# A change to a kernel

A Trainium2 kernel in raw Bass. Each change is traced through the code before it is run; then its result is given, and at the end why.

## The inputs

The reference program's inputs, by name, type and shape:

~~~text
x: float32 [16, 128, 256]
ctx_1024: float32 [16, 128, 256]
mask_SxS2_fk0: float32 [128, 128]
mask_BxS2_bf0: bool [16, 128]
L0_attn_W_in: float32 [256, 512]
L0_attn_conv_w: float32 [256, 1, 3]
L0_attn_W_B: float32 [256, 16]
L0_attn_W_C: float32 [256, 16]
L0_attn_W_delta: float32 [256, 256]
L0_attn_delta_base: float32 [256]
L0_attn_W_tau: float32 [256, 256]
L0_attn_A_log: float32 [256, 16]
L0_attn_W_out: float32 [256, 256]
L0_xattn_Wq: float32 [256, 256]
L0_xattn_bq: float32 [256]
L0_xattn_Wk: float32 [256, 256]
L0_xattn_bk: float32 [256]
L0_xattn_Wv: float32 [256, 256]
L0_xattn_bv: float32 [256]
L0_xattn_Wo: float32 [256, 256]
L0_xattn_bo: float32 [256]
L0_ffn_gate_w: float32 [256, 4]
L0_ffn_gate_b: float32 [4]
L0_ffn_sw1: float32 [2, 256, 1024]
L0_ffn_sb1: float32 [2, 1024]
L0_ffn_sw2: float32 [2, 1024, 256]
L0_ffn_sb2: float32 [2, 256]
L0_ffn_rw1: float32 [4, 256, 1024]
L0_ffn_rb1: float32 [4, 1024]
L0_ffn_rw2: float32 [4, 1024, 256]
L0_ffn_rb2: float32 [4, 256]
L1_attn_Wq: float32 [256, 512]
L1_attn_Wkv: float32 [256, 1024]
L1_attn_Wo: float32 [512, 256]
L1_xattn_W_q: float32 [256, 256]
L1_xattn_b_q: float32 [256]
L1_xattn_W_k: float32 [256, 256]
L1_xattn_b_k: float32 [256]
L1_xattn_W_v: float32 [256, 256]
L1_xattn_b_v: float32 [256]
L1_xattn_W_o: float32 [256, 256]
L1_xattn_b_o: float32 [256]
L1_ffn_Wr: float32 [8, 256]
L1_ffn_br: float32 [8]
L1_ffn_W1: float32 [8, 1024, 256]
L1_ffn_b1: float32 [8, 1024]
L1_ffn_W2: float32 [8, 256, 1024]
L1_ffn_b2: float32 [8, 256]
L1_ffn_gamma: float32 [256]
L1_ffn_beta: float32 [256]
~~~

## The kernel

This version passes the check below. Parts that the changes do not touch are left out, as marked.

~~~python
from contextlib import ExitStack
import numpy as np
import concourse.bass as bass
from concourse import mybir
ALU = mybir.AluOpType
ACT = mybir.ActivationFunctionType
AX = mybir.AxisListType
F32 = mybir.dt.float32
F32R = mybir.dt.float32r
U8 = mybir.dt.uint8
P = 128
BATCH, SEQ, DM = 16, 128, 256
TILES = BATCH
KT = DM // P
GB = 4
GROUPS = TILES // GB
GT = GB * SEQ
# ... lines 18 to 20 left out
        self.engine, self.sem = engine, sem
# ... lines 22 to 27 left out
        self.before, self.links = self.done, links
# ... lines 29 to 32 left out
class Core:
# ... lines 34 to 37 left out
    def stage_sems(self, prefix, names):
        return {n: self.nc.alloc_semaphore(prefix + n) for n in names.split()}
    def retire(self, sems):
        nc, handles = self.nc, list(sems.values())
        numbers = sorted(h.num for h in handles)
        with nc.Block() as block:
            @block.sync
            def _(sp):
                at = 0
                while at < len(numbers):
                    end = at
                    while end + 1 < len(numbers) and numbers[end + 1] == numbers[end] + 1:
                        end += 1
                    sp.sem_clear(range(numbers[at], numbers[end] + 1))
                    at = end + 1
# ... lines 53 to 56 left out
def product(nc, out, lhs, rhs, first, last, skip=False):
# ... lines 58 to 61 left out
def variance(core, dve, chain, variance_ready, tiles=slice(0, TILES)):
    nc, st = core.nc, core.stats[:, tiles, :]
    mean, var, diff = (core.ln[:, i, tiles] for i in range(3))
    nc.vector.tensor_tensor(diff, st[:, :, 1], st[:, :, 4], ALU.subtract)
    nc.vector.tensor_tensor(mean, st[:, :, 1], st[:, :, 4], ALU.add)
    chain.link(nc.vector.tensor_tensor(var, st[:, :, 2], st[:, :, 5], ALU.add))
    nc.vector.tensor_scalar(mean, mean, 0.5, None, ALU.mult)
    nc.vector.tensor_scalar(var, var, 1.0 / DM, LN_EPS, ALU.mult, ALU.add)
# ... lines 70 to 79 stand in the diff
def load(core, w):
    nc = core.nc
    x_in, st = core.sem("x_in"), core.stats
    ident_set = core.sem("ident_set")
    with nc.Block() as block:
        @block.sync
        def _(sp):
            sp.dma_start(core.x[:], w["x"]).then_inc(x_in, 16)
        @block.gpsimd
        def _(pool):
            nc.gpsimd.memset(core.minus_half[:], -0.5)
# ... lines 91 to 95 left out
        def _(dve):
            dve.wait_ge(x_in, 16)
            for t in range(TILES):
                nc.vector.bn_stats(st[:, t, :], core.x[:, t, :])
def state_space(core, w):
    nc, x, ident = core.nc, core.x, core.ident
    STATE = w["A_log"].shape[2]
# ... lines 103 to 106 left out
    with ExitStack() as ctx:
# ... lines 108 to 116 left out
        raw = [w_in, w_bc, w_delta, w_tau, w_out]
        split = [(sb(f"hi{i}", t.shape, F32R), sb(f"lo{i}", t.shape, F32R)) for i, t in enumerate(raw)]
        s_in, s_bc, s_delta, s_tau, s_out = split
# ... lines 120 to 128 left out
        padded = sb("padded", [P, KT, GB, PAD])
# ... lines 130 to 141 left out
        xn = y[:].rearrange("p k (b d) -> p (k b) d", d=DM)
# ... lines 143 to 151 left out
        names = ("w_loaded w_high w_low small_set pick_ready rate_exp rate_set variance_ready scale_ready "
                 "xn_ready xnt_moved xnt_high xnt_low xn_added z_ready z_taken conv_ready tanh_ready u_ready "
# ... lines 154 to 159 left out
        def run(engine, front, slot, close, chain=None, links=0):
# ... lines 161 to 175 left out
        with nc.Block() as block:
            @block.sync
            def _(sp):
                sp.dma_start(w_in, w["W_in"]).then_inc(s["w_loaded"], 16)
                sp.dma_start(conv[:], w["conv_w"]).then_inc(s["w_loaded"], 16)
                for r in range(2):
                    for j, name in enumerate(("W_B", "W_C")):
                        at = (2 * r + j) * STATE
                        sp.dma_start(w_bc[:, :, at:at + STATE],
                                     w[name]).then_inc(s["w_loaded"], 16)
                sp.dma_start(w_delta, w["W_delta"]).then_inc(s["w_loaded"], 16)
                sp.dma_start(w_tau, w["W_tau"]).then_inc(s["w_loaded"], 16)
                sp.dma_start(w_out, w["W_out"]).then_inc(s["w_loaded"], 16)
                sp.dma_start(base[:], w["delta_base"]).then_inc(s["w_loaded"], 16)
                sp.dma_start(a_log[:], w["A_log"]).then_inc(s["w_loaded"], 16)
            LOADS = 11
            @block.gpsimd
            def _(pool):
# ... lines 194 to 196 left out
                pool.wait_ge(s["small_set"], 3)
                for half in range(2):
                    at = pick[:]
                    nc.gpsimd.affine_select(out=at, in_=at, compare_op=ALU.not_equal, fill=1.0,
                                            base=-2 * STATE * half, pattern=[[-1, 2 * STATE]],
# ... lines 202 to 211 stand in the diff
                def front(g):
                    pool.wait_ge(s["xn_ready"], g + 1)
                    xg = x[:, bass.ds(g * GB, GB), :]
                    nc.gpsimd.tensor_tensor(xg, xg, xn, ALU.add).then_inc(s["xn_added"], 1)
                def weigh_c(i, parity):
# ... lines 217 to 244 left out
                        multiply(i + 1, 0)
                    if p or before:
                        weigh_c(i - 1, (p + 1) % 2)
                    if p == 3 and after:
                        front(g + 1)
# ... lines 250 to 257 stand in the diff
                        pe.wait_ge(s["x_updated"], g)
                    for k in range(KT):
                        for t in range(GB):
                            last = nc.tensor.transpose(ps_z[k][:, t * P:(t + 1) * P],
                                                       xn[:, t, k * P:(k + 1) * P], ident[:])
                        last.then_inc(s["xnt_moved"], 1)
                def project(g, half):
                    for m in range(KT):
# ... lines 266 to 269 left out
                        for k in range(KT):
                            cols = slice((KT * half + m) * P, (KT * half + m + 1) * P)
# ... lines 272 to 311 left out
                def project_out(g):
                    pe.wait_ge(s["y_low"], g + 1)
                    for t in range(GB):
                        for k in range(KT):
                            last = product(nc, ps_z[t // 2][:, (t % 2) * DM:(t % 2 + 1) * DM],
                                           [a[:, k, t * P:(t + 1) * P] for a in act],
                                           [a[:, k, :] for a in s_out], k == 0, k == KT - 1)
                        if t % 2:
# ... lines 320 to 325 stand in the diff
                    spread(g, 0, 0, s["b_taken"], s["b_spread"])
                def slot(g, p, before, after):
                    if p + 1 < PAIRS:
                        spread(g, p + 1, 0, s["b_taken"], s["b_spread"])
                    spread(g, p, 1, s["c_taken"], s["c_spread"])
# ... lines 331 to 352 left out
            def _(ac):
                ac.wait_ge(s["w_loaded"], 16 * LOADS)
                ac.wait_ge(s["small_set"], 1)
                for i, (t, (hi, lo)) in enumerate(zip(raw, split)):
                    nc.scalar.activation(hi[:], t, ACT.Copy).then_inc(s["w_high"], 1)
# ... lines 358 to 360 left out
                ac.wait_ge(s["rate_set"], 1)
                ac.wait_ge(s["w_low"], len(raw))
# ... lines 363 to 478 left out
                        tanh_gate(g + 1, False)
                    if p == 5 and after:
                        take_bc(g + 1)
                    if p == 6 and after:
                        log(g + 1)
# ... lines 484 to 493 stand in the diff
                nc.vector.tensor_scalar(conv[:], conv[:], 0.5, None, ALU.mult)
                dve.wait_ge(s["rate_exp"], 1)
                nc.vector.tensor_scalar(half_rate[:], rate[:], -0.5, None, ALU.mult)
                nc.vector.tensor_scalar(rate_kept[:], rate[:], -1.0, LEAST_A, ALU.mult, ALU.max)
                link(nc.vector.tensor_scalar(rate[:], rate[:], -1.0, None, ALU.mult))
                dve.sem_inc(s["rate_set"], 1)
                dve.sem_inc(s["outputs_added"], 2)
# ... lines 501 to 514 stand in the diff
                        nc.vector.tensor_tensor(xnt[1][:, k, :], ps_z[k][:], xnt[0][:, k, :].bitcast(F32),
                                                ALU.subtract).then_inc(s["xnt_low"], 1)
                def convolve(g):
                    dve.wait_ge(s["z_taken"], 4 * g + KT)
                    for j in range(3):
                        for c in range(KT):
# ... lines 521 to 534 left out
                def value_low(g):
                    dve.wait_ge(s["u_high"], g + 1)
                    nc.vector.tensor_tensor(act[1][:], u[:], act[0][:].bitcast(F32),
                                            ALU.subtract).then_inc(s["u_low"], 1)
                def z1_low(g):
                    for m in range(KT):
                        dve.wait_ge(s["z1_high"], KT * g + m + 1)
                        nc.vector.scalar_tensor_tensor(out=xnt[1][:, m, :], in0=ps_z[1 - m][:],
                                                       scalar=base[:, m:m + 1], in1=xnt[0][:, m, :].bitcast(F32),
                                                       op0=ALU.add, op1=ALU.subtract).then_inc(s["z1_low"], 1)
# ... lines 545 to 547 left out
                def log1p(g):
                    dve.wait_ge(s["one_plus_ready"], g + 1)
                    link(nc.vector.scalar_tensor_tensor(out=tanh_v[:], in0=half_v[:], scalar=-1.0, in1=tanh_v[:],
                                                        op0=ALU.add, op1=ALU.subtract))
                    dve.wait_ge(s["ln_ready"], g + 1)
                    for c in range(KT):
                        last = nc.vector.tensor_tensor(tanh_v[:, c, :].rearrange("p (b s) -> p b s", s=SEQ), inner[:, c],
                                                       tanh_v[:, c, :].rearrange("p (b s) -> p b s", s=SEQ),
                                                       ALU.subtract)
# ... lines 557 to 563 left out
                def bc_low(g):
                    dve.wait_ge(s["bc_high"], g + 1)
                    low = slice(2 * STATE, 4 * STATE)
                    nc.vector.tensor_tensor(bc[low, :], bc_sum[low, :], bc[low, :].bitcast(F32),
                                            ALU.subtract).then_inc(s["bc_low"], 1)
# ... lines 569 to 587 left out
                def result_low(g):
                    dve.wait_ge(s["y_high"], g + 1)
                    nc.vector.tensor_tensor(act[1][:], y[:], act[0][:].bitcast(F32),
                                            ALU.subtract).then_inc(s["y_low"], 1)
                def update(g):
                    for j in range(GB // 2):
                        dve.wait_ge(s["out_ready"], (GB // 2) * g + j + 1)
                        xg = x[:, bass.ds(g * GB + 2 * j, 2), :]
# ... lines 596 to 599 left out
                    for t in range(GB):
                        nc.vector.bn_stats(core.stats[:, bass.ds(g * GB + t, 1), :].squeeze(1),
                                           x[:, bass.ds(g * GB + t, 1), :].squeeze(1))
                def scan(i, parity):
# ... lines 604 to 609 left out
                    dve.wait_ge(s["outputs_added"], i + 1)
                    dve.wait_ge(s["input_ready"], 1 + i + 1)
                    for k in range(2):
                        for c in range(KT):
                            last = nc.vector.tensor_tensor_scan(h[:, parity, k, c], a[:, k, c], e[:, k, c], 0.0,
# ... lines 615 to 621 stand in the diff
                    value_low(g)
                    z1_low(g)
                    one_plus(g)
                    log1p(g)
                    start(g)
                    bc_low(g)
                    invert(g * PAIRS, 0, True)
                def slot(g, p, before, after):
                    i = g * PAIRS + p
                    if after:
                        if p == 3:
                            layer_norm(g + 1)
# ... lines 634 to 671 left out
def cross_attention(core, w, name, masked):
    nc, x, ident = core.nc, core.x, core.ident
    HEADS, HD = 16, DM // 16
# ... lines 675 to 679 left out
    UB = 2
# ... lines 681 to 685 left out
    with ExitStack() as ctx:
# ... lines 687 to 690 left out
        raw = [sb(n, [P, KT, DM]) for n in ("w_q", "w_k", "w_v", "w_o")]
        split = [(sb(f"hi{i}", t.shape, F32R), sb(f"lo{i}", t.shape, F32R)) for i, t in enumerate(raw)]
        s_q, s_k, s_v, s_o = split
# ... lines 694 to 698 left out
        if masked:
            padded = sb("padded", [P, TILES, SEQ], U8)
            causal = sb("causal", [P, SEQ])
            mask = sb("mask", [P, TILES, SEQ])
            keep = sb("keep", [P, TILES, SEQ])
        xn = sb("xn", [P, UB, DM])
# ... lines 705 to 719 left out
        names = ("w_loaded w_high w_low side_set variance_ready scale_ready cn_loaded cn_turned cn_high "
                 "cn_low k_ready k_taken v_ready v_taken xn_ready bias_added xn_turned xn_high xn_low q_ready q_scaled "
# ... lines 722 to 724 left out
        s = core.stage_sems(name + "_", names)
        LOADS = 9 + 2 * masked
        taken = s["scores_taken"] if masked else s["shift_ready"]
        def run(engine, front, step, chain=None, links=0):
# ... lines 729 to 747 left out
        with nc.Block() as block:
            @block.sync
            def _(sp):
                for t, n in zip(raw, ("Wq", "Wk", "Wv", "Wo")):
                    sp.dma_start(t[:], w[f"{name}_{n}"]).then_inc(s["w_loaded"], 16)
                sp.dma_start(b_q[:], w[f"{name}_bq"]).then_inc(s["w_loaded"], 16)
                sp.dma_start(b_k[:], w[f"{name}_bk"]).then_inc(s["w_loaded"], 16)
                sp.dma_start(b_v[:], w[f"{name}_bv"].partition_broadcast(P)).then_inc(s["w_loaded"], 16)
                sp.dma_start(b_o[:], w[f"{name}_bo"].partition_broadcast(P)).then_inc(s["w_loaded"], 16)
                sp.dma_start(side[:], w["side"]).then_inc(s["w_loaded"], 16)
                if masked:
                    sp.dma_start(padded[:], w["padding"].partition_broadcast(P)).then_inc(s["w_loaded"], 16)
                    sp.dma_start(causal[:], w["causal"]).then_inc(s["w_loaded"], 16)
                with sp.Fori(0, UNITS) as t:
                    sp.wait_ge(s["cn_turned"], t + 1)
                    sp.dma_start(context[:], w["context"][:, bass.ds(t * UB, UB), :]).then_inc(s["cn_loaded"], 16)
            @block.gpsimd
            def _(pool):
# ... lines 766 to 774 stand in the diff
                    nc.gpsimd.tensor_tensor(xu, xu, b_o[:].unsqueeze(1).to_broadcast([P, UB, DM]),
                                            ALU.add).then_inc(s["bias_added"], 1)
                def step(k, c):
                    n, t, _, there = at(k, c, 0)
                    if masked and there:
                        pool.wait_ge(s["scores_masked"], n + 1)
                        pool.wait_ge(s["probs_turned"], n + 1)
                        nc.gpsimd.tensor_tensor(shifted[:, c % ROWS], masked_s[:, c % 2],
                                                top[:, c % ROWS].unsqueeze(2).to_broadcast([P, 4, SEQ]),
                                                ALU.subtract).then_inc(s["shift_ready"], 1)
# ... lines 785 to 788 left out
            def _(pe):
# ... lines 790 to 795 left out
                def turn(t, first=False):
                    pe.wait_ge(s["cn_loaded"], 16 * t + 16)
                    pe.wait_ge(s["xn_ready"], t + 1)
# ... lines 799 to 801 left out
                    for bank, source, turned in ((ps_f[0], context, "cn_turned"), (ps_f[1], xn, "xn_turned")):
# ... lines 803 to 807 left out
                def project(t):
                    for bank, weights, source, low, ready in ((ps_f[0], s_k, cnt, "cn_low", "k_ready"),
                                                              (ps_f[1], s_q, xnt, "xn_low", "q_ready")):
                        pe.wait_ge(s[low], t + 1)
# ... lines 812 to 825 left out
                def front(t):
                    turn(t, True)
                    pe.wait_ge(s["w_low"], len(raw))
                    project(t)
                    project_v(t)
                def step(k, c):
                    n, t, _, there = at(k, c, 0)
                    if there:
                        r, cols = c % ROWS, slice(c // ROWS % UB * SEQ, (c // ROWS % UB + 1) * SEQ)
# ... lines 835 to 893 left out
            def _(ac):
                ac.wait_ge(s["w_loaded"], 16 * LOADS)
                for i, (t, (hi, lo)) in enumerate(zip(raw, split)):
                    nc.scalar.activation(hi[:], t[:], ACT.Copy).then_inc(s["w_high"], 1)
# ... lines 898 to 900 left out
                def turned_high(t):
                    for bank, parts, turned, high in ((ps_f[0], cnt, "cn_turned", "cn_high"),
                                                      (ps_f[1], xnt, "xn_turned", "xn_high")):
                        ac.wait_ge(s[turned], t + 1 + (parts is cnt))
                        nc.scalar.activation(parts[0][:].rearrange("p k t -> p (k t)"), bank[:],
                                             ACT.Copy).then_inc(s[high], 1)
# ... lines 907 to 954 left out
            def _(dve):
                chain = Chain(dve, s["chain"])
                link = chain.link
                variance(core, dve, chain, s["variance_ready"])
# ... lines 959 to 963 left out
                def layer_norm(t):
                    for b in range(UB):
                        last = nc.vector.tensor_scalar(xn[:, b, :], x[:, bass.ds(t * UB + b, 1), :].squeeze(1),
                                                       core.ln[:, 0, bass.ds(t * UB + b, 1)],
                                                       core.ln[:, 3, bass.ds(t * UB + b, 1)],
                                                       ALU.subtract, ALU.mult)
                    last.then_inc(s["xn_ready"], 1)
                def turned_low(t):
                    for bank, (high, low), ready, done in ((ps_f[0], cnt, "cn_high", "cn_low"),
                                                           (ps_f[1], xnt, "xn_high", "xn_low")):
                        dve.wait_ge(s[ready], t + 1)
                        nc.vector.tensor_tensor(low[:].rearrange("p k t -> p (k t)"), bank[:],
                                                high[:].rearrange("p k t -> p (k t)").bitcast(F32),
                                                ALU.subtract).then_inc(s[done], 1)
                def take_k(t, i):
                    dve.wait_ge(s["k_ready"], t + 1)
                    kept = keep[:, bass.ds(t * UB, UB), :].rearrange("p b t -> p (b t)")
# ... lines 981 to 992 left out
                    for b in range(UB):
                        last = nc.vector.tensor_tensor(
                            v[:, i, b, :, 0:HD], ps_f[0][:, b * DM:(b + 1) * DM].rearrange("p (h d) -> p h d", d=HD),
                            b_v[:].rearrange("p (h d) -> p h d", d=HD), ALU.add)
                    last.then_inc(s["v_taken"], 1)
# ... lines 998 to 1004 stand in the diff
                        nc.vector.tensor_scalar(keep[:], padded[:], -1.0, 1.0, ALU.mult, ALU.add)
                        nc.vector.tensor_scalar(mask[:], padded[:], NEG, None, ALU.mult).then_inc(s["mask_ready"], 1)
                        dve.wait_ge(s["mask_ready"], 1)
                        nc.vector.tensor_tensor(mask[:], mask[:], causal[:].unsqueeze(1).to_broadcast([P, TILES, SEQ]),
                                                ALU.add).then_inc(s["mask_ready"], 1)
# ... lines 1010 to 1014 left out
                def step(k, c):
                    n, t, b, there = at(k, c, 0)
                    if ahead(c, 3):
                        layer_norm(t + 1)
# ... lines 1019 to 1029 left out
                    if there:
# ... lines 1031 to 1033 left out
                        if masked:
                            dve.wait_ge(s["shift_ready"], n + 1)
                            mask_b = mask[:, bass.ds(b, 1), :].to_broadcast([P, 4, SEQ])
# ... lines 1037 to 1041 left out
                        else:
                            link(nc.vector.tensor_reduce(top[:, r], scores, AX.X, ALU.max))
                            dve.wait_ge(s["probs_turned"], n + 1)
                            nc.vector.tensor_tensor(shifted[:, r], scores,
                                                    top[:, r].unsqueeze(2).to_broadcast([P, 4, SEQ]),
                                                    ALU.subtract).then_inc(s["shift_ready"], 1)
                    if ends(c, PROJECT):
                        dve.wait_ge(s["mixed_high"], at(k, c, PROJECT)[2] + 1)
                        nc.vector.tensor_tensor(mixed_t[1][:], ps_p[:, 0:DM].rearrange("p (k t) -> p k t", k=KT),
                                                mixed_t[0][:].bitcast(F32), ALU.subtract).then_inc(s["mixed_low"], 1)
                    if ends(c, ADD):
                        _, u, e, _ = at(k, c, ADD)
                        xb = x[:, bass.ds(e, 1), :].squeeze(1)
# ... lines 1055 to 1058 left out
                        nc.vector.bn_stats(core.stats[:, bass.ds(e, 1), :].squeeze(1), xb)
# ... lines 1060 to 1068 left out
def experts(core, w, name, shared, routed, softmax_first, out=None):
# ... lines 1070 to 1072 left out
    FF = w[f"{name}_W1"].shape[3]
    FT = FF // P
    STEPS = 2 * GROUPS * FT
    UP, HID, RING = 3, 3, 4
    LAG = 3
    TOP = 2
    with ExitStack() as ctx:
# ... lines 1080 to 1084 left out
        logits_t = sb("logits_t", [routed, TILES * SEQ])
        b_r, b_1, b_2 = sb("b_r", [P, routed]), sb("b_1", [P, E, FT]), sb("b_2", [P, E, DM])
        before = sb("before", [P, routed, routed])
        raw = sb("raw_1", [P, KT, FF]), sb("raw_2", [P, FT, DM])
# ... lines 1089 to 1092 left out
        xnt = (sb("xnt_hi", [P, KT, TILES * SEQ], F32R), sb("xnt_lo", [P, KT, TILES * SEQ], F32R))
        y = sb("y", [P, TILES, DM]) if final else x
        normal = [y[:, g * GB:(g + 1) * GB, :] for g in range(GROUPS)] if final else \
            [sb(f"xn{g}", [P, GB, DM]) for g in range(2)] * 2
        hid = sb("hid", [P, HID, GT])
        hid_hi, hid_lo = sb("hid_hi", [P, RING, GT], F32R), sb("hid_lo", [P, RING, GT], F32R)
        gates = sb("gates", [P, TILES, E])
        score, excess = sb("score", [P, TILES, routed]), sb("excess", [P, TILES, routed])
        rank, best = sb("rank", [P, TILES, routed]), sb("best", [P, TILES])
        above, equal = (sb(n, [P, TILES, routed, routed]) for n in ("above", "equal"))
# ... lines 1103 to 1108 left out
        names = ("small_loaded w_loaded w_high w_split router_ready variance_ready scale_ready xn_ready xn_turned xn_high "
                 "xn_low columns_set logits_turned logits_copied logits_ready excess_ready exp_ready up_ready hid_ready hid_high hid_low down_done acc_taken variance2_ready scale2_ready "
                 "bias_copied x_updated beta_added stored chain")
        s = core.stage_sems(name + "_", names)
# ... lines 1113 to 1115 left out
        with nc.Block() as block:
            @block.sync
            def _(sp):
                sp.dma_start(w_r[:, :, 0:routed], w[f"{name}_Wr"]).then_inc(s["small_loaded"], 16)
                for t, n in ((b_1, "b1"), (before, "before")):
                    sp.dma_start(t[:], w[f"{name}_{n}"]).then_inc(s["small_loaded"], 16)
                for t, n in ((b_r, "br"), (b_2, "b2")) + (((gamma, "gamma"), (beta, "beta")) if final else ()):
                    sp.dma_start(t[:], w[f"{name}_{n}"].partition_broadcast(P)).then_inc(s["small_loaded"], 16)
                with sp.Fori(0, E) as e:
                    sp.wait_ge(s["w_split"], 2 * e + 2)
                    for t, n in zip(raw, ("W1", "W2")):
                        sp.dma_start(t[:], w[f"{name}_{n}"][bass.ds(e, 1)].squeeze(0)).then_inc(s["w_loaded"], 16)
                if final:
                    for g in range(GROUPS):
                        sp.wait_ge(s["x_updated"], g + 1)
                        sp.dma_start(out[:, g * GB:(g + 1) * GB, :],
                                     x[:, g * GB:(g + 1) * GB, :]).then_inc(s["stored"], 16)
                    sp.wait_ge(s["stored"], 16 * GROUPS)
            @block.gpsimd
            def _(pool):
# ... lines 1136 to 1138 left out
                inverse_deviation(core, pool, s["variance_ready"], s["scale_ready"])
# ... lines 1140 to 1143 left out
                nc.gpsimd.tensor_tensor(w_r_lo[:], w_r[:], w_r_hi[:].bitcast(F32),
                                        ALU.subtract).then_inc(s["router_ready"], 1)
                if shared:
                    nc.gpsimd.memset(gates[:, :, 0:shared], 1.0 / shared).then_inc(s["router_ready"], 1)
                with pool.Fori(0, PAIRS) as e2:
                    for j in range(2):
                        e = 2 * e2 + j
                        pool.wait_ge(s["w_loaded"], 32 * e + 32)
                        pool.wait_ge(s["down_done"], RING + GROUPS * FT * e)
                        for i, (t, (hi, lo)) in enumerate(zip(raw, (w_1[j], w_2[j]))):
                            nc.gpsimd.tensor_tensor(hi[:], t[:], zero[:].to_broadcast(t.shape),
                                                    ALU.add).then_inc(s["w_high"], 1)
                            pool.wait_ge(s["w_high"], 2 * e + i + 1)
                            nc.gpsimd.tensor_tensor(lo[:], t[:], hi[:].bitcast(F32),
                                                    ALU.subtract).then_inc(s["w_split"], 1)
                if final:
                    pool.wait_ge(s["xn_ready"], GROUPS)
                    nc.gpsimd.tensor_tensor(x[:], x[:], beta[:].unsqueeze(1).to_broadcast([P, TILES, DM]),
# ... lines 1162 to 1168 stand in the diff
                pe.wait_ge(s["router_ready"], 2 + bool(shared))
                def turn(g):
                    pe.wait_ge(s["xn_ready"], g + 1)
                    if g >= 2:
                        pe.wait_ge(s["xn_low"], KT * (g - 1))
                    for k in range(KT):
                        for t in range(GB):
                            last = nc.tensor.transpose(ps_x[g][k][:, t * P:(t + 1) * P],
                                                       normal[g][:, t, k * P:(k + 1) * P], ident[:])
                        last.then_inc(s["xn_turned"], 1)
                def route(g):
                    pe.wait_ge(s["xn_low"], KT * g + KT)
# ... lines 1181 to 1186 left out
                def turn_back(g):
                    pe.wait_ge(s["logits_copied"], g + 1)
                    for t in range(GB * g, GB * g + GB):
# ... lines 1190 to 1201 left out
                with pe.Fori(0, PAIRS) as e2:
                    for n in range(STEPS + LAG):
# ... lines 1204 to 1213 left out
                        if d >= 0:
# ... lines 1215 to 1220 left out
                            for t in range(GB):
# ... lines 1222 to 1227 left out
            def _(ac):
# ... lines 1229 to 1233 left out
                for g in range(GROUPS):
                    if g >= 2:
                        copy_logits(g - 2)
                    for k in range(KT):
                        ac.wait_ge(s["xn_turned"], KT * g + k + 1)
                        nc.scalar.activation(xnt[0][:, k, g * GT:(g + 1) * GT], ps_x[g][k][:],
                                             ACT.Copy).then_inc(s["xn_high"], 1)
# ... lines 1241 to 1247 left out
                with ac.Fori(0, PAIRS) as e2:
                    nc.scalar.activation(b_now[:], b_1[:, bass.ds(2 * e2, 2), :], ACT.Copy).then_inc(s["bias_copied"], 1)
# ... lines 1250 to 1265 left out
            def _(dve):
                chain = Chain(dve, s["chain"])
                link = chain.link
                variance(core, dve, chain, s["variance_ready"])
                dve.wait_ge(s["scale_ready"], 1)
                def layer_norm(g):
                    if not final and g >= 2:
                        dve.wait_ge(s["xn_turned"], KT * (g - 1))
                    for t in range(GB):
# ... lines 1275 to 1280 stand in the diff
                    for k in range(KT):
                        dve.wait_ge(s["xn_high"], KT * g + k + 1)
                        cols = slice(g * GT, (g + 1) * GT)
                        nc.vector.tensor_tensor(xnt[1][:, k, cols], ps_x[g][k][:], xnt[0][:, k, cols].bitcast(F32),
                                                ALU.subtract).then_inc(s["xn_low"], 1)
                dve.wait_ge(s["small_loaded"], 16 * SMALL)
                dve.wait_ge(s["logits_ready"], 1)
                wide = [P, TILES, routed]
                link(nc.vector.tensor_tensor(score[:], ps_r[:, 0:TILES * routed].rearrange("p (t e) -> p t e", e=routed),
                                             b_r[:].unsqueeze(1).to_broadcast(wide), ALU.add))
                link(nc.vector.tensor_reduce(best[:], score[:], AX.X, ALU.max))
                nc.vector.tensor_tensor(excess[:], score[:], best[:].unsqueeze(2).to_broadcast(wide),
                                        ALU.subtract).then_inc(s["excess_ready"], 1)
# ... lines 1294 to 1301 left out
                square = [P, TILES, routed, routed]
# ... lines 1303 to 1319 left out
                def two_experts(e2, finish):
                    for n in range(STEPS - FT + FIRST_ACC + 1):
                        if n < STEPS:
                            dve.wait_ge(s["hid_high"], HID + e2 * STEPS + n + 1)
                            nc.vector.tensor_tensor(hid_lo[:, n % RING, :], hid[:, n % HID, :],
                                                    hid_hi[:, n % RING, :].bitcast(F32),
                                                    ALU.subtract).then_inc(s["hid_low"], 1)
                        r, late = divmod(n + BIAS_LEAD - FIRST_ACC, FT)
                        if late == 0 and 0 <= r < STEPS // FT:
                            j, g, _ = group_of(r * FT)
                            for t in range(GB * g, GB * g + GB):
                                last = nc.vector.scalar_tensor_tensor(
                                    out=y[:, t, :], in0=b_2[:, bass.ds(2 * e2 + j, 1), :].squeeze(1),
                                    scalar=gates[:, t, bass.ds(2 * e2 + j, 1)], in1=y[:, t, :],
# ... lines 1334 to 1336 left out
                        if late == 0 and 0 <= r < STEPS // FT:
# ... lines 1338 to 1340 left out
                            for t in range(GB):
                                yt = y[:, g * GB + t, :]
                                last = nc.vector.scalar_tensor_tensor(
                                    out=yt, in0=ps_a[r % 2][t // 2][:, (t % 2) * DM:(t % 2 + 1) * DM],
                                    scalar=gates[:, g * GB + t, bass.ds(2 * e2 + j, 1)], in1=yt,
# ... lines 1346 to 1353 left out
                def statistics(g):
                    for t in range(g * GB, (g + 1) * GB):
                        last = nc.vector.bn_stats(core.stats[:, t, :], y[:, t, :])
                    if final:
                        link(last)
                        variance(core, dve, chain, s["variance2_ready"], slice(g * GB, (g + 1) * GB))
                def normalise_result(g):
                    dve.wait_ge(s["scale2_ready"], g + 1)
                    dve.wait_ge(s["beta_added"], 1)
                    for t in range(g * GB, (g + 1) * GB):
                        last = nc.vector.scalar_tensor_tensor(out=y[:, t, :], in0=y[:, t, :],
                                                              scalar=core.ln[:, 0, t:t + 1], in1=gamma[:],
                                                              op0=ALU.subtract, op1=ALU.mult)
                    link(last)
                    for t in range(g * GB, (g + 1) * GB):
                        last = nc.vector.scalar_tensor_tensor(out=x[:, t, :], in0=y[:, t, :],
                                                              scalar=core.ln[:, 3, t:t + 1], in1=x[:, t, :],
# ... lines 1371 to 1381 left out
def self_attention(core, w):
    nc, x, ident = core.nc, core.x, core.ident
    HEADS, HD = 8, 64
    INNER = HEADS * HD
    SIDES = P // HD
    JT = INNER // P
# ... lines 1388 to 1390 left out
    RING = 4
    with ExitStack() as ctx:
        def sb(n, shape, dt=F32):
            return ctx.enter_context(nc.sbuf_tensor(f"a_{n}", shape, dt))
        def ps(n):
            return ctx.enter_context(nc.psum_tensor(f"a_ps_{n}", [P, GT], F32))
        raw = [sb("w_q", [P, KT, INNER]), sb("w_kv", [P, KT, 2 * INNER]), sb("w_o", [P, JT, DM])]
        split = [(sb(f"hi{i}", t.shape, F32R), sb(f"lo{i}", t.shape, F32R)) for i, t in enumerate(raw)]
        s_q, s_kv, s_o = split
        minus_half = sb("minus_half", [P, 2 * HEADS])
        less_scale = sb("less_scale", [P, 1])
        xn = sb("xn", [P, RING, DM])
# ... lines 1403 to 1408 left out
        probs = sb("probs", [P, SIDES, JT * SEQ])
        inv_sum = sb("inv_sum", [P, SIDES, JT])
        mixed = sb("mixed", [P, INNER])
        mixed_t = (sb("mixed_hi", [P, JT, SEQ], F32R), sb("mixed_lo", [P, JT, SEQ], F32R))
        ps_q, ps_k = ps("q"), ps("k")
# ... lines 1414 to 1420 stand in the diff
        s = core.stage_sems("a_", names)
        FIRST, PEELED, LAST = -2, 1, TILES + 1
        LOOPS = (TILES - 4) // RING
        def turns(engine, step, chain=None, links=0):
            def plain(t):
                step(t, t % RING, lambda n: 0 <= t + n < TILES)
# ... lines 1427 to 1433 left out
                if chain:
                    chain.leave(LOOPS)
            for t in range(PEELED + LOOPS * RING, LAST):
                plain(t)
        with nc.Block() as block:
# ... lines 1439 to 1455 stand in the diff
                        pool.wait_ge(s["squares_summed"], t + 2)
                        n = norm[:, (at + 1) % RING, :]
                        nc.gpsimd.tensor_tensor(n, n, minus_half[:], ALU.pow).then_inc(s["norm_ready"], 1)
                    if on(2):
                        pool.wait_ge(s["q_copied"], t + 3)
                        pool.wait_ge(s["k_copied"], t + 3)
                        qk_at = qk[:, (at + 2) % RING]
                        nc.gpsimd.tensor_tensor(squares[:], qk_at, qk_at, ALU.mult).then_inc(s["squares_ready"], 1)
# ... lines 1464 to 1470 stand in the diff
                        pe.wait_ge(s["unit_ready"], t + 1)
                        if on(1):
                            pe.wait_ge(s["q_copied"], t + 2)
                            pe.wait_ge(s["k_copied"], t + 2)
                        for c in range(JT):
# ... lines 1476 to 1490 left out
                    if on(2):
                        pe.wait_ge(s["xn_ready"], t + 3)
                        if on(-1):
                            pe.wait_ge(s["x_updated"], t)
                        for k in range(KT):
                            last = nc.tensor.transpose(ps_x[:, k * P:(k + 1) * P],
                                                       xn[:, (at + 2) % RING, k * P:(k + 1) * P], ident[:])
                        last.then_inc(s["xn_turned"], 1)
                    if on(0):
                        pe.wait_ge(s["qt_ready"], t + 1)
                        pe.wait_ge(s["kt_ready"], t + 1)
                        for o in range(SIDES):
                            part = slice(o * HD, (o + 1) * HD)
                            for c in range(JT):
                                last = nc.tensor.matmul(ps_s[o][:, c * SEQ:(c + 1) * SEQ], k_t[part, c, :],
                                                        q_t[part, c, :], start=True, stop=True)
                            last.then_inc(s["scores_ready"], 1)
                    if on(2):
# ... lines 1509 to 1519 stand in the diff
                            for k in range(KT):
                                last = product(nc, bank[:], [a[:, k, :] for a in xnt], [a[:, k, :] for a in weights],
                                               k == 0, k == KT - 1)
                            last.then_inc(s[ready], 1)
                    if on(0):
                        for o in range(SIDES):
                            pe.wait_ge(s["probs_ready"], SIDES * t + o + 1)
                            for c in range(JT):
                                last = nc.tensor.matmul(ps_o[o][:, c * VW:(c + 1) * VW],
                                                        probs[:, o, c * SEQ:(c + 1) * SEQ],
                                                        v[:, at, SIDES * c + o, :], start=True, stop=True)
                        last.then_inc(s["heads_ready"], 1)
# ... lines 1532 to 1539 stand in the diff
                    if on(0):
                        ac.wait_ge(s["q_turned"], t + 1)
                        nc.scalar.activation(q_t[:].rearrange("p c t -> p (c t)"), ps_q[:],
                                             ACT.Copy).then_inc(s["qt_ready"], 1)
                    if on(-1):
                        ac.wait_ge(s["mixed_turned"], t)
                        nc.scalar.activation(mixed_t[0][:].rearrange("p c t -> p (c t)"), ps_v[:],
                                             ACT.Copy).then_inc(s["mixed_high"], 1)
                    if on(2):
                        ac.wait_ge(s["xn_turned"], t + 3)
                        nc.scalar.activation(xnt[0][:].rearrange("p k t -> p (k t)"), ps_x[:, 0:DM],
                                             ACT.Copy).then_inc(s["xn_high"], 1)
# ... lines 1552 to 1565 left out
            def _(dve):
                chain = Chain(dve, s["chain"])
                link = chain.link
                variance(core, dve, chain, s["variance_ready"])
                dve.wait_ge(s["consts_set"], 1)
                dve.wait_ge(s["scale_ready"], 1)
                def entry(a, j):
                    return a[:, bass.ds(j, 1), :].squeeze(1)
                def layer_norm(j, at):
                    nc.vector.tensor_scalar(xn[:, at % RING, :], entry(x, j), core.ln[:, 0, bass.ds(j, 1)],
# ... lines 1576 to 1581 stand in the diff
                        dve.wait_ge(s["k_turned"], t + 1)
                        nc.vector.tensor_copy(k_t[:].rearrange("p c t -> p (c t)"), ps_k[:]).then_inc(s["kt_ready"], 1)
                    if on(-1):
                        dve.wait_ge(s["mixed_high"], t)
                        nc.vector.tensor_tensor(mixed_t[1][:].rearrange("p c t -> p (c t)"), ps_v[:],
                                                mixed_t[0][:].rearrange("p c t -> p (c t)").bitcast(F32),
                                                ALU.subtract).then_inc(s["mixed_low"], 1)
                    if on(2):
                        dve.wait_ge(s["xn_high"], t + 3)
                        nc.vector.tensor_tensor(xnt[1][:].rearrange("p k t -> p (k t)"), ps_x[:, 0:DM],
                                                xnt[0][:].rearrange("p k t -> p (k t)").bitcast(F32),
                                                ALU.subtract).then_inc(s["xn_low"], 1)
# ... lines 1594 to 1599 left out
                    if on(3):
                        layer_norm(t + 3, at + 3)
# ... lines 1602 to 1684 left out
def decoder(nc, w, out):
    with ExitStack() as ctx:
        core = Core(nc, ctx)
        core.x = core.keep("x_stream", [P, TILES, DM])
        core.stats = core.keep("stats", [P, TILES, 6])
        core.ln = core.keep("ln", [P, 4, TILES])
        core.minus_half = core.keep("minus_half", [P, TILES])
        core.ident = core.keep("ident", [P, P])
# ... lines 1693 to 1714 left out
~~~

## The check

Each version is built for the chip and then run in the instruction-level simulator with its race detector on. The run must end, and the outputs must be finite and agree with the reference within bounds. A version can fail by a data race, a semaphore race, a deadlock, NaN or inf, wrong values, a read of memory that it has not written, or a refusal by the build. The simulator fills memory that was never written with NaN and refuses most reads of bytes that still belong to an earlier tile. The race detector takes semaphore waits and drains, with what follows from them, as order. Queue order serves between TensorE's matmuls and transposes, except in the row-tile case below; on another engine it does not order a compute instruction's write after an earlier compute instruction's read, whatever the distance. It also counts as data races, when nothing orders them, two engines on one PSUM bank and 32-partition quadrant, reads included; two matmuls from different row tiles of one tiling mode into one bank and quadrant; and two Pool instructions in which different Q7 cores both read or both write the same 16 partitions, the cores being counted from each operand's start partition. A wait on an engine's compute instruction covers its earlier compute instructions. Most reads of SBUF or PSUM bytes last written under another tensor's name are refused, padding included.

## Change 1, to the kernel above

~~~diff
--- before.py
+++ after.py
@@ -70,10 +70,15 @@
     chain.link(nc.vector.tensor_tensor(diff, diff, diff, ALU.mult))
     nc.vector.scalar_tensor_tensor(out=var, in0=diff, scalar=0.25, in1=var,
                                    op0=ALU.mult, op1=ALU.add).then_inc(variance_ready, 1)
-def inverse_deviation(core, pool, variance_ready, scale_ready, tiles=slice(0, TILES), count=1):
+def inverse_deviation(core, pool, variance_ready, scale_ready, parts=((0, GB), (GB, TILES)), count=1):
     pool.wait_ge(variance_ready, count)
-    core.nc.gpsimd.tensor_tensor(core.ln[:, 3, tiles], core.ln[:, 1, tiles], core.minus_half[:, tiles],
-                                 ALU.pow).then_inc(scale_ready, 1)
+    for start, end in parts:
+        core.nc.gpsimd.tensor_tensor(core.ln[:, 3, start:end], core.ln[:, 1, start:end],
+                                     core.minus_half[:, start:end], ALU.pow).then_inc(scale_ready, 1)
+def split_low(core, dve, raw, split, w_high, w_low):
+    for i, (whole, (high, low)) in enumerate(zip(raw, split)):
+        dve.wait_ge(w_high, i + 1)
+        core.nc.vector.tensor_tensor(low[:], whole, high[:].bitcast(F32), ALU.subtract).then_inc(w_low, 1)
 def normalise(core, out, tile):
     return core.nc.vector.tensor_scalar(out, core.x[:, tile, :], core.ln[:, 0, tile:tile + 1],
                                         core.ln[:, 3, tile:tile + 1], ALU.subtract, ALU.mult)
@@ -202,10 +207,6 @@
                                             channel_multiplier=1).then_inc(s["pick_ready"], 1)
                     pool.wait_ge(s["pick_ready"], half + 1)
                 inverse_deviation(core, pool, s["variance_ready"], s["scale_ready"])
-                pool.wait_ge(s["w_loaded"], 16 * LOADS)
-                for i, (t, (hi, lo)) in enumerate(zip(raw, split)):
-                    pool.wait_ge(s["w_high"], i + 1)
-                    nc.gpsimd.tensor_tensor(lo[:], t, hi[:].bitcast(F32), ALU.subtract).then_inc(s["w_low"], 1)
                 pool.sem_inc(s["weighing_b"], 4)
                 pool.sem_inc(s["weighted_b"], 4)
                 pool.sem_inc(s["weighted_c"], 2)
@@ -250,8 +251,6 @@
                 run(pool, front, slot, lambda: weigh_c(GROUPS * PAIRS - 1, 1))
             @block.tensor
             def _(pe):
-                pe.wait_ge(s["w_low"], len(raw))
-                pe.wait_ge(s["rate_set"], 1)
                 def turn(g, first):
                     pe.wait_ge(s["xn_ready"], g + 1)
                     if not first:
@@ -320,6 +319,8 @@
                             last.then_inc(s["out_ready"], 1)
                 def front(g):
                     turn(g, True)
+                    pe.wait_ge(s["w_low"], len(raw))
+                    pe.wait_ge(s["rate_set"], 1)
                     project(g, 0)
                     project(g, 1)
                     project_u(g)
@@ -484,10 +485,21 @@
                 run(ac, front, slot, lambda: result_high(GROUPS - 1), chain, KT)
             @block.vector
             def _(dve):
+                def layer_norm(g):
+                    for t in range(GB):
+                        last = nc.vector.tensor_scalar(xn[:, t, :], x[:, bass.ds(g * GB + t, 1), :].squeeze(1),
+                                                       core.ln[:, 0, bass.ds(g * GB + t, 1)],
+                                                       core.ln[:, 3, bass.ds(g * GB + t, 1)],
+                                                       ALU.subtract, ALU.mult)
+                    last.then_inc(s["xn_ready"], 1)
                 chain = Chain(dve, s["chain"])
                 link = chain.link
                 variance(core, dve, chain, s["variance_ready"])
+                dve.wait_ge(s["scale_ready"], 1)
+                layer_norm(0)
+                dve.wait_ge(s["scale_ready"], 2)
                 dve.wait_ge(s["w_loaded"], 16 * LOADS)
+                split_low(core, dve, raw, split, s["w_high"], s["w_low"])
                 dve.wait_ge(s["small_set"], 2)
                 dve.wait_ge(s["pick_ready"], 2)
                 nc.vector.tensor_copy(pick_r[:], pick[:])
@@ -501,14 +513,6 @@
                 dve.sem_inc(s["input_ready"], 1)
                 dve.sem_inc(s["state_ready"], 2)
                 dve.sem_inc(s["x_updated"], 1)
-                dve.wait_ge(s["scale_ready"], 1)
-                def layer_norm(g):
-                    for t in range(GB):
-                        last = nc.vector.tensor_scalar(xn[:, t, :], x[:, bass.ds(g * GB + t, 1), :].squeeze(1),
-                                                       core.ln[:, 0, bass.ds(g * GB + t, 1)],
-                                                       core.ln[:, 3, bass.ds(g * GB + t, 1)],
-                                                       ALU.subtract, ALU.mult)
-                    last.then_inc(s["xn_ready"], 1)
                 def turned_low(g):
                     for k in range(KT):
                         dve.wait_ge(s["xnt_high"], KT * g + k + 1)
@@ -615,7 +619,6 @@
                                                                 ALU.mult, ALU.add)
                     last.then_inc(s["state_ready"], 1)
                 def front(g):
-                    layer_norm(g)
                     turned_low(g)
                     convolve(g)
                     value(g)
@@ -766,9 +769,6 @@
                 nc.gpsimd.memset(v[:, :, :, :, HD:VW], 1.0).then_inc(s["ones_set"], 1)
                 inverse_deviation(core, pool, s["variance_ready"], s["scale_ready"])
                 pool.wait_ge(s["w_loaded"], 16 * LOADS)
-                for i, (t, (hi, lo)) in enumerate(zip(raw, split)):
-                    pool.wait_ge(s["w_high"], i + 1)
-                    nc.gpsimd.tensor_tensor(lo[:], t[:], hi[:].bitcast(F32), ALU.subtract).then_inc(s["w_low"], 1)
                 def front(t):
                     pool.wait_ge(s["xn_ready"], t + 1)
                     xu = x[:, bass.ds(t * UB, UB), :]
@@ -998,7 +998,9 @@
                 def front(t):
                     dve.wait_ge(s["scale_ready"], 1)
                     layer_norm(t)
+                    dve.wait_ge(s["scale_ready"], 2)
                     dve.wait_ge(s["w_loaded"], 16 * LOADS)
+                    split_low(core, dve, [t[:] for t in raw], split, s["w_high"], s["w_low"])
                     nc.vector.tensor_scalar(b_scaled[:], b_q[:], HD ** -0.5, None, ALU.mult).then_inc(s["side_set"], 1)
                     turned_low(t)
                     if masked:
@@ -1162,7 +1164,7 @@
                                             ALU.add).then_inc(s["beta_added"], 1)
                     for g in range(GROUPS):
                         inverse_deviation(core, pool, s["variance2_ready"], s["scale2_ready"],
-                                          slice(g * GB, (g + 1) * GB), g + 1)
+                                          ((g * GB, (g + 1) * GB),), g + 1)
             @block.tensor
             def _(pe):
                 pe.sem_inc(s["down_done"], RING + GROUPS * FT)
@@ -1275,6 +1277,7 @@
                         last = normalise(core, normal[g][:, t, :], GB * g + t)
                     last.then_inc(s["xn_ready"], 1)
                 layer_norm(0)
+                dve.wait_ge(s["scale_ready"], 2)
                 for g in range(GROUPS):
                     if g + 1 < GROUPS:
                         layer_norm(g + 1)
@@ -1414,7 +1417,7 @@
         ps_v = ps("v")
         ps_x = ps("x")
         ps_s, ps_o = ([ps(f"{n}{i}") for i in range(2)] for n in "so")
-        names = ("w_loaded w_high w_low consts_set variance_ready scale_ready xn_ready xn_turned xn_high xn_low "
+        names = ("Wq_loaded Wkv_loaded Wo_loaded w_high w_low consts_set variance_ready scale_ready xn_ready xn_turned xn_high xn_low "
                  "q_ready k_ready v_ready q_copied k_copied v_copied squares_ready squares_summed norm_ready unit_ready "
                  "q_turned k_turned qt_ready kt_ready scores_ready probs_ready heads_ready mixed_ready mixed_turned "
                  "mixed_high mixed_low out_ready x_updated chain")
@@ -1439,17 +1442,13 @@
             @block.sync
             def _(sp):
                 for t, n in zip(raw, ("Wq", "Wkv", "Wo")):
-                    sp.dma_start(t[:], w[f"a_{n}"]).then_inc(s["w_loaded"], 16)
+                    sp.dma_start(t[:], w[f"a_{n}"]).then_inc(s[f"{n}_loaded"], 16)
             @block.gpsimd
             def _(pool):
                 nc.gpsimd.memset(v[:, :, :, HD:VW], 1.0)
                 nc.gpsimd.memset(less_scale[:], -SCALE)
                 nc.gpsimd.memset(minus_half[:], -0.5).then_inc(s["consts_set"], 1)
                 inverse_deviation(core, pool, s["variance_ready"], s["scale_ready"])
-                pool.wait_ge(s["w_loaded"], 16 * len(raw))
-                for i, (t, (hi, lo)) in enumerate(zip(raw, split)):
-                    pool.wait_ge(s["w_high"], i + 1)
-                    nc.gpsimd.tensor_tensor(lo[:], t[:], hi[:].bitcast(F32), ALU.subtract).then_inc(s["w_low"], 1)
                 pool.wait_ge(s["consts_set"], 1)
                 def step(t, at, on):
                     if on(1):
@@ -1464,7 +1463,6 @@
                 turns(pool, step)
             @block.tensor
             def _(pe):
-                pe.wait_ge(s["w_low"], len(raw))
                 pe.wait_ge(s["consts_set"], 1)
                 def step(t, at, on):
                     if on(0):
@@ -1509,11 +1507,13 @@
                         pe.wait_ge(s["xn_low"], t + 3)
                     if on(-1):
                         pe.wait_ge(s["mixed_low"], t)
+                        pe.wait_ge(s["w_low"], 3)
                         for c in range(JT):
                             last = product(nc, ps_x[:, DM:2 * DM], [a[:, c, :] for a in mixed_t],
                                            [a[:, c, :] for a in s_o], c == 0, c == JT - 1)
                         last.then_inc(s["out_ready"], 1)
                     if on(2):
+                        pe.wait_ge(s["w_low"], 2)
                         for bank, weights, ready in ((ps_q, [a[:] for a in s_q], "q_ready"),
                                                      (ps_k, [a[:, :, 0:INNER] for a in s_kv], "k_ready"),
                                                      (ps_v, [a[:, :, INNER:] for a in s_kv], "v_ready")):
@@ -1532,8 +1532,8 @@
                 turns(pe, step)
             @block.scalar
             def _(ac):
-                ac.wait_ge(s["w_loaded"], 16 * len(raw))
-                for i, (t, (hi, lo)) in enumerate(zip(raw, split)):
+                for t, (hi, _), n in zip(raw, split, ("Wq", "Wkv", "Wo")):
+                    ac.wait_ge(s[f"{n}_loaded"], 16)
                     nc.scalar.activation(hi[:], t[:], ACT.Copy).then_inc(s["w_high"], 1)
                 nc.scalar.preload_act_table(ACT.Exp)
                 def step(t, at, on):
@@ -1576,6 +1576,8 @@
                                             core.ln[:, 3, bass.ds(j, 1)], ALU.subtract,
                                             ALU.mult).then_inc(s["xn_ready"], 1)
                 layer_norm(0, 0)
+                dve.wait_ge(s["scale_ready"], 2)
+                split_low(core, dve, [t[:] for t in raw], split, s["w_high"], s["w_low"])
                 dve.sem_inc(s["x_updated"], 1)
                 def step(t, at, on):
                     if on(0):
~~~

### Trace

1. Hunks in the diff's order.
   - `inverse_deviation`: `tiles` becomes `parts`, default (0,4) and (4,16), so `scale_ready` rises by one per part. A new `split_low` runs the low-half subtraction on Vector.
   - `state_space` Pool: the `w_loaded` wait and the five `lo` subtractions go.
   - `state_space` PE: the waits on `w_low` and `rate_set` move behind `turn(g, True)`.
   - `state_space` DVE: `layer_norm(0)` moves ahead of setup, `split_low` is added, and `front` loses `layer_norm(g)`.
   - `cross_attention`: the low halves move from Pool to DVE `front`.
   - `experts`: the second-variance call passes one part, and a wait for `scale_ready` 2 is added.
   - `self_attention`: three load semaphores replace one, PE waits for `w_low` 2 and 3 inside `step`, ACT waits per weight, and DVE does `split_low`.

2. `inverse_deviation`. Pool waits `variance_ready` >= 1, then writes `ln[:,3,0:4]` (count 1) and `ln[:,3,4:16]` (count 2). Could DVE read a scale before it exists? After count 1, `state_space` and `experts` read tiles 0 to 3, `cross_attention` reads tiles 0 and 1 if `t` is 0, and `self_attention` reads tile 0. All are inside the first part. Each stage then waits for 2 before any later tile. While DVE reads columns 0 to 3, Pool writes columns 4 to 15, so the bytes are disjoint. Both Pool operands start at partition 0, so each Q7 core keeps its own 16 partitions. Both increments come from Pool, whose queue the Trainium skill describes as strict FIFO (per Q7 core), and an instruction completes only when all eight cores are done. Count 1 therefore belongs to the first part.

3. The mean in `ln[:,0]` is a DVE write read by a later DVE instruction. It precedes the `var` instruction that raises `variance_ready`; Pool waits on that and DVE waits on Pool. The read-after-write is covered by `dve.wait_ge(s["scale_ready"], 1)`, not by queue order.

4. The final `experts` call passes `((g * GB, (g + 1) * GB),)`, a tuple holding one pair. The loop runs once and `scale2_ready` rises by one per g. `normalise_result` waits for g+1: 1 for g=0, 4 for g=3. The counts agree. The fifth argument is `parts` and the sixth is `count`, which matches the signature.

5. `split_low` operands. `whole` is F32 in SBUF, `high` is F32R viewed as F32, and `low` is F32R in SBUF. Vector already performs this form for `act[1]`. In `state_space` the entries of `raw` are used unsliced by ACT, so they are access patterns and are passed as such. The other two callers pass `t[:]`. Shapes follow `t.shape`. Every operand is legal.

6. Visibility of `whole` and `high`. DVE waits `w_high` i+1; ACT raised it after waiting for the load. In `self_attention` DVE has no direct wait on `Wq_loaded`, but ACT's `ac.wait_ge(s[f"{n}_loaded"], 16)` stands before the copy whose increment DVE waits for. The order follows through ACT. Each load semaphore has one DMA and is waited at its full 16, so no partial completions mix.

7. `state_space` deadlock question: DVE now waits for five `w_high` before it sets `rate_set`. ACT needs `w_loaded` 176 (11 DMAs) and `small_set` 1 for those copies; the printed waits before them need nothing from DVE. Pool reaches `inverse_deviation` through `small_set`, `pick_ready` and `variance_ready`, and DVE supplies the last one first. DVE then splits (`w_low` 5), takes `rate_exp` and raises `rate_set`. ACT waits for `rate_set`, then `w_low`; PE turns first, then waits for both. No cycle shows. Lines 194-196 and 358-360 are left out.

8. `xn` is a view of `y`. Is it written early over bytes still in use? No printed DVE setup instruction touches `y`. If `raw` shared `y`, the former kernel's `layer_norm(0)` would have had no printed wait on Pool's low-half reads: it waited `scale_ready`, raised before them, and `rate_exp`. The declarations in lines 108-116 are left out, so this is an inference and not a proof.

9. Raw weights that may sit in scratch: DVE now reads them, and queue order does not protect a later DVE write. The first DVE write after setup is `xnt[1]` in `turned_low`. It waits for `xnt_high`, which ACT raises only after its `ac.wait_ge(s["w_low"], len(raw))`. That count of 5 needs all five DVE subtractions complete. Later DVE writes follow this same wait. Setup writes go to `pick_r`, `conv`, `half_rate`, `rate_kept` and `rate`, separate names from the five weights.

10. Waits removed from Pool there: `w_loaded` 176 and `w_high` 1 to 5. Pool's printed next data work is `front`, which waits `xn_ready` and adds `xn` to `x`. Tiles 0 to 3 of `x` were read by `layer_norm(0)`, whose last instruction raises `xn_ready`. A wait on it covers the earlier three tiles. Pool's scan multiplications stand mostly in lines left out; the spread they consume comes after PE's waits for `w_low` and `rate_set`.

11. PE's early `turn(0, True)` reads `xn` after `xn_ready` 1 and `ident`, prepared in the load stage. It writes `ps_z`, and no printed setup work uses PSUM. `project` reads the splits only after `pe.wait_ge(s["w_low"], len(raw))`; `pick_r`, needed by `spread`, precedes `rate_set` through the DVE link. `xn_ready` still counts once per group: `layer_norm(0)` gives 1, and p==3 with g=0 gives 2. `layer_norm` contains no `link`, so chain counts do not move.

12. `cross_attention`. DVE `front`: `xn_ready` 1, `scale_ready` 2, all loads, `w_low` 1 to 4, then `turned_low`. PE `front` turns before waiting for `w_low` 4, and ACT's high copies wait only for loads. Pool keeps `pool.wait_ge(s["w_loaded"], 16 * LOADS)` ahead of its `b_o` read. The weights are own tensors. Nothing circular appears.

13. `self_attention`, t=-2: PE `on(2)` waits `xn_ready` 1, turns tile 0, waits `xn_low` 1 and `w_low` 2, then uses `s_q` and `s_kv`, indices 0 and 1. DVE has passed all of `split_low` before `step(-2)`. At t=1, `on(-1)` becomes true and waits `w_low` 3 before `s_o`, index 2. A middle trip, t=6, and the last, t=16, find 3 already there. ACT's three copies precede its wait for `xn_turned` 1, so DVE cannot starve.

14. Pool there no longer waits on loads; its step reads `minus_half`, norms and `qk`, guarded by `consts_set`, `squares_summed` and `q_copied`/`k_copied`. The name `w_loaded` leaves the list, and no printed line of this stage still indexes it. Two more semaphores are allocated; the full count cannot be formed from the printed lines.

15. Forecast. No fault was found in the printed lines. The riskiest new access is DVE reading raw `state_space` weights that may live in reused scratch. ACT's wait for `w_low` 5 before `xnt_high` closes it. The unseen declarations and the semaphore total leave some doubt; a pass is expected.

Verdict before the run: it passes the check (chance of passing: 86 in 100).

### Result

The version passed the check.

## Why change 1 passed

A near version failed with a data race:

~~~text
RaceCondition: Single-core race (core 0)
READ(x0_b_o) without proper synchronization with prior op WRITE(x0_b_o) that updates x0_w_loaded to 128, but this READ only waited on x0_w_loaded >= 0. The prior op is SDMA packets on HWDGE queue of SP (qSPDynamicHW) engines 0,1,2,3,4,5,6,7,8,9,10,11,12,13,14,15 (#19 on engine 0).
Prior Instruction I-2143 :  SP DMACopy out=[dt.float32@x0_b_o_set:[[256, 128], [1, 256]]] in=[dt.float32@in_x0_bo_set:[[0, 128], [1, 256]]] queue=qSPDynamicHW mode=Copy oob_is_err=True cce_op=AluOpType.bypass single_packet=False ant_dge_precooked=True  update:S[x0_w_loaded]+=16
[cut]
~~~

From that version to this one:

~~~diff
--- before.py
+++ after.py
@@ -769,4 +769,5 @@
                 nc.gpsimd.memset(v[:, :, :, :, HD:VW], 1.0).then_inc(s["ones_set"], 1)
                 inverse_deviation(core, pool, s["variance_ready"], s["scale_ready"])
+                pool.wait_ge(s["w_loaded"], 16 * LOADS)
                 def front(t):
                     pool.wait_ge(s["xn_ready"], t + 1)
~~~

The easiest place to break was Pool's bias read in `cross_attention`. Pool no longer splits the weights, so `pool.wait_ge(s["w_loaded"], 16 * LOADS)` might look left over. It still guards `b_o` in Pool's `front`, where `xu` gets `b_o[:]` added. The other waits printed before that read are the one on `variance_ready` inside `inverse_deviation` and `pool.wait_ge(s["xn_ready"], t + 1)`. For t = 0 DVE raises both, in `variance` and in `layer_norm(t)`, before it waits for `w_loaded`, so there they order nothing about the loads.

The near version lacks just that Pool wait. Its message names the write and read of `x0_b_o`: the DMA brings `x0_w_loaded` to 128 and the read "only waited on x0_w_loaded >= 0". The figure fits, since `b_o` is the eighth load and 8 × 16 = 128. The kept wait asks for all loads, 9 × 16 = 144 unmasked or 11 × 16 = 176 masked, which also avoids trusting a partial count.

The deciding rule is that a read of DMA data must be ordered after the data has landed, which the DMA's full completion count shows. The Trainium skill's page "DMA: Bandwidth & Descriptors" says that only the full count shows the data has landed, and the message applies it.

DVE's new reads of raw and high halves are ordered by `dve.wait_ge(w_high, i + 1)`, since ACT copies only after its own load wait.

On a chip. No chip run of this version is shown, and a pass in the simulator leaves that open.

The trace in hindsight. The forecast was right. Step 12 decided it: it names the kept `pool.wait_ge(s["w_loaded"], 16 * LOADS)` ahead of the `b_o` read. It gave that one sentence and did not show that `xn_ready` alone would not cover the load; step 15 put the main risk in `state_space` instead. Steps 7, 8, 9 and 14 rested partly on left-out lines: setup waits, the storage of `raw`, and the semaphore total. The pass settles for the simulator that no deadlock, race on the raw weights or build refusal arises; step 8's guess about where `raw` lives stays unshown.

To carry over. When work moves off an engine and leaves its DMA wait behind, check every later read on that engine before calling the wait spare. If the signal still waited on is now raised before its producer's own load wait, it does not order the load.
